# A change to a kernel

A Trainium2 kernel in raw Bass. Each change is traced through the code before it is run; then its result is given, and at the end why.

## The inputs

From the reference program:

~~~python
kernel_name = 'mk_macaron_d1_jaxref_r4_c71fda'
_drawn_inputs = setup_inputs
def setup_inputs(seed: int=0):
    np.random.seed(seed)
    _w = jnp.asarray
    def _L0_attn_setup():
        import jax, jax.numpy as jnp
        import numpy as np
        D_MODEL = 256
        key = jax.random.key(seed)
        kx, kq, kk, kv, ko = jax.random.split(key, 5)
        s = 1.0 / np.sqrt(D_MODEL)
        return {'x': jax.random.normal(kx, (4, 1024, D_MODEL), dtype=jnp.float32), 'W_q': jax.random.normal(kq, (D_MODEL, D_MODEL), dtype=jnp.float32) * s, 'W_k': jax.random.normal(kk, (D_MODEL, D_MODEL), dtype=jnp.float32) * s, 'W_v': jax.random.normal(kv, (D_MODEL, D_MODEL), dtype=jnp.float32) * s, 'W_o': jax.random.normal(ko, (D_MODEL, D_MODEL), dtype=jnp.float32) * s}
    _L0_attn_in = _L0_attn_setup()
    def _L0_ffn_setup():
        import jax, jax.numpy as jnp
        import numpy as np
        B, S, H, FF, E = (4, 1024, 256, 1024, 8)
        EPS = 1e-05
        key = jax.random.key(seed)
        ks = jax.random.split(key, 8)
        std = 0.02
        return {'x': jax.random.normal(ks[0], (B, S, H), jnp.float32), 'norm_weight': jnp.ones((H,), jnp.float32), 'router_w': jax.random.normal(ks[1], (E, H), jnp.float32) * std, 'router_b': jnp.zeros((E,), jnp.float32), 'fc1_w': jax.random.normal(ks[2], (E, FF, H), jnp.float32) * std, 'fc1_b': jnp.zeros((E, FF), jnp.float32), 'fc2_w': jax.random.normal(ks[3], (E, H, FF), jnp.float32) * std, 'fc2_b': jnp.zeros((E, H), jnp.float32)}
    _L0_ffn_in = _L0_ffn_setup()
    _d = {'L0_attn_x': _L0_attn_in['x'], 'L0_attn_W_q': _L0_attn_in['W_q'], 'L0_attn_W_k': _L0_attn_in['W_k'], 'L0_attn_W_v': _L0_attn_in['W_v'], 'L0_attn_W_o': _L0_attn_in['W_o'], 'L0_ffn_norm_weight': _L0_ffn_in['norm_weight'], 'L0_ffn_router_w': _L0_ffn_in['router_w'], 'L0_ffn_router_b': _L0_ffn_in['router_b'], 'L0_ffn_fc1_w': _L0_ffn_in['fc1_w'], 'L0_ffn_fc1_b': _L0_ffn_in['fc1_b'], 'L0_ffn_fc2_w': _L0_ffn_in['fc2_w'], 'L0_ffn_fc2_b': _L0_ffn_in['fc2_b']}
    _x0 = _d['L0_attn_x']
    _d['L0_attn_x'] = jax.random.normal(jax.random.fold_in(jax.random.key(seed), 1), (32, 512, 256), dtype=_x0.dtype)
    del _x0
    return _d
def setup_inputs(seed=0):
    import zlib
    import numpy as np
    out = dict(_drawn_inputs(seed))
    spreads = {'L0_ffn_norm_weight': (1.0, 0.2),
     'L0_ffn_router_b': (0.0, 0.525),
     'L0_ffn_fc1_b': (0.0, 0.276),
     'L0_ffn_fc2_b': (0.0, 0.1)}
    factors = {}
    for name, (base, spread) in spreads.items():
        noise = np.random.default_rng([zlib.crc32(name.encode()), seed]).standard_normal(out[name].shape)
        drawn = base * np.exp(spread * noise) if base else spread * noise
        out[name] = jnp.asarray(drawn.astype(out[name].dtype))
    for name, factor in factors.items():
        out[name] = (out[name] * factor).astype(out[name].dtype)
    return out
~~~

## The kernel

This version passes the check below. Parts that the changes do not touch are left out, as marked.

~~~python
from contextlib import ExitStack
import concourse.bass as bass
from concourse import mybir
from concourse.alu_op_type import AluOpType as ALU
F32 = mybir.dt.float32
F16 = mybir.dt.float16
BF16 = mybir.dt.bfloat16
I32 = mybir.dt.int32
U32 = mybir.dt.uint32
U8 = mybir.dt.uint8
I16 = mybir.dt.int16
ACT = mybir.ActivationFunctionType
AX = mybir.AxisListType
class Steps:
    def __init__(self, engine, sem):
        self.engine, self.sem, self.n = engine, sem, 0
    def done(self, instruction):
        instruction.then_inc(self.sem, 1)
        self.n = self.n + 1
    def sync(self):
        self.engine.wait_ge(self.sem, self.n)
    def link(self, instruction):
        self.done(instruction)
        self.sync()
# ... lines 25 to 31 stand in the diff
    NE, _, FF = fc1_t.shape
    CAP = T // NE
    NT = T // P
    KD = D // P
    KF = FF // P
    TG = S // P
    NG = T // S
    NC = CAP // S
    SLOTS = CAP // P
    FC1 = (2, 3, 7)
    EPS = 1e-5
    WS = 64.0
# ... lines 44 to 46 left out
    BITS = 30
    ROUNDS = ((BITS - 16) // 2, 4, 4)
# ... lines 49 to 53 left out
    RING = 4
    WIDE = 8
# ... lines 56 to 58 left out
    outf = out.rearrange("b s d -> (b s) d")
    x1_d = nc.dram_tensor("x1_d", [T, D], F32).ap()
    z_d = nc.dram_tensor("z_d", [T, D], F32).ap()
    gate_d = nc.dram_tensor("gate_d", [NE * T, 1], F32).ap()
    def group(d, g):
        return d.rearrange("(g j p) d -> g p j d", p=P, j=TG)[g]
# ... lines 65 to 67 left out
    with ctx:
        def sb(name, shape, dt, stack=ctx):
            return stack.enter_context(nc.sbuf_tensor(name, shape, dt))
        def sem(name):
            return ctx.enter_context(nc.semaphore(name))
# ... lines 73 to 75 left out
        ones = sb("ones", [P, P], F32)
        before = sb("before", [P, P], F32)
# ... lines 78 to 92 left out
        rb = sb("rb", [P, NE], F32)
# ... lines 94 to 96 left out
        rws = sb("rws", [P, KD, NE], F32)
# ... lines 98 to 100 left out
        g_l = sb("g_l", [P, KD, D], F16)
        m_h = sb("m_h", [P, KD, D], F16)
        m_l = sb("m_l", [P, KD, D], F16)
        logits = sb("logits", [P, NT, NE], F32)
# ... lines 105 to 111 stand in the diff
        w2_st = sb("w2_st", [P, KF, D], F32, ffn)
        b2_st = sb("b2_st", [P, D], F32, ffn)
        w1_h = sb("w1_h", [P, 2, KD, FF], F16, ffn)
# ... lines 115 to 171 left out
        keys = [sb("key_1", [P, NE * P], F16, rout), sb("key_2", [P, NE * P], F16, rout)]
        byte = sb("byte", [P, 2, NE * P], F16, rout)
        thr_m = sb("thr_m", [P, P], F32, rout)
# ... lines 175 to 198 stand in the diff
        rinv = sb("rinv", [P, TG], F32, att)
        att.close()
        ps = [ctx.enter_context(nc.psum_tensor(f"ps{i}", [P, 2, 512], F32)) for i in range(4)]
        def bank(i):
            return ps[i // 2][:, i % 2, :]
        s_phase = sem("s_phase")
        s_pool, s_dve, s_act = sem("s_pool"), sem("s_dve"), sem("s_act")
        s_const, s_small, s_split = sem("s_const"), sem("s_small"), sem("s_split")
        s_wst = sem("s_wst")
        s_gm, s_gmh = sem("s_gm"), sem("s_gmh")
        s_in = [sem(f"s_in{i}") for i in range(WIDE)]
        s_mv, s_scale, s_z = sem("s_mv"), sem("s_scale"), sem("s_z")
        s_zst = [sem("s_zst0"), sem("s_zst1")]
        s_x2st = [sem("s_x2st0"), sem("s_x2st1")]
        s_tp, s_th, s_tl = sem("s_tp"), sem("s_th"), sem("s_tl")
        s_lg, s_lge = sem("s_lg"), sem("s_lge")
# ... lines 215 to 235 left out
        s_ptp, s_pth, s_ptl = sem("s_ptp"), sem("s_pth"), sem("s_ptl")
        s_o, s_x2 = sem("s_o"), sem("s_x2")
# ... lines 238 to 249 stand in the diff
        ENGINES = 5
        def stage_end(engine, k):
# ... lines 252 to 254 left out
        def _(sp):
            steps = Steps(sp, None)
            for dst, src in ((nw[:, :], norm_w), (rb[:, :], router_b.rearrange("(a e) -> a e", a=1).broadcast_to([P, NE])),
                             (b1[:, :, :], fc1_b),
                             (rw[:, :, :], router_t.rearrange("(k p) e -> p k e", p=P))):
                sp.dma_start(dst, src).then_inc(s_small, 16)
            def attention_weights():
# ... lines 262 to 268 stand in the diff
                    g = WIDE * i + u
                    wait(sp, s_z, g - WIDE + 1)
                    sp.dma_start(xin[:, u], packed(xf, g)).then_inc(s_in[u], 16)
                    if on(g - LEAD):
                        z_out(g - LEAD, (u - LEAD) % 2)
            def z_out(g, v):
                sp.wait_ge(s_z, g + 1)
                sp.dma_start(packed(z_d, g), zz[:, v]).then_inc(s_zst[v], 16)
# ... lines 277 to 282 left out
            sp.dma_start(x1_d.rearrange("(a b) d -> a (b d)", b=8), xf.rearrange("(a b) d -> a (b d)", b=8)).then_inc(s_copy, 16)
            for u in range(2):
                sp.wait_ge(s_zst[u], 16 * (NG // 2))
            stage_end(sp, 1)
            def ffn_loads(layer):
                N0, E0 = layer * NC * NE, layer * NE
                LAST = NC * NE
                def w1_in(E):
                    wait(sp, s_w1, KD * E)
                    sp.dma_start(w1_st[:, :, :], fc1_t[E - E0].rearrange("(k p) f -> p k f", p=P)).then_inc(s_w1d, 16)
                def w2_in(E):
                    wait(sp, s_w2, 4 * E)
                    wait(sp, s_b2, E)
                    sp.dma_start(w2_st[:, :, :], fc2_t[E - E0].rearrange("(k p) d -> p k d", p=P)).then_inc(s_w2d, 16)
                    sp.dma_start(b2_st[:, :], fc2_b[E - E0].rearrange("(a d) -> a d", a=1).broadcast_to([P, D])).then_inc(s_b2d, 16)
                def columns(n):
                    wait(sp, s_h, KF * (n - 1))
                    for t in range(TG):
                        sp.wait_ge(s_xsl, TG * n + t + 1)
                        sp.dma_start_transpose(xt[:, n % 2, :, :, t * P:(t + 1) * P].rearrange("p h k s -> p (h k) s"),
                                               xs[:, t].rearrange("p h d -> p (h d)")).then_inc(s_xt[n % 2], 16)
# ... lines 304 to 306 left out
                sp.wait_ge(s_gate, layer + 1)
                sp.dma_start(gate_d.rearrange("(e t p) a -> t e (p a)", e=NE, p=P), gate[:, :, :]).then_inc(s_gate_d, 16)
# ... lines 309 to 319 left out
                            w2_in(ahead)
            ffn_loads(0)
# ... lines 322 to 344 stand in the diff
                    columns(zc[:, z % 3], zr, s_zc)
            x_in(0)
# ... lines 347 to 349 left out
            for u in range(2):
                sp.wait_ge(s_x2st[u], 16 * (NG // 2))
                sp.wait_ge(s_zst[u], 16 * NG)
# ... lines 353 to 356 left out
        def _(pool):
            steps = Steps(pool, s_pool)
# ... lines 359 to 378 left out
            pool.tensor_copy(one_two_three[:, :], iota_i[:, 1:4]).then_inc(s_const, 1)
            pool.iota(slot_row[:, :], pattern=[[1, SLOTS * P]], base=0, channel_multiplier=0, allow_small_or_imprecise_dtypes=True)
# ... lines 381 to 387 stand in the diff
                steps.link(pool.tensor_tensor(a, v, eps[:, 0:n, :], ALU.add))
                steps.link(pool.tensor_tensor(r, a, minus_half[:, 0:n, :], ALU.pow))
                steps.link(pool.tensor_tensor(q, v, r, ALU.mult))
# ... lines 391 to 403 stand in the diff
            def gate_sums(layer):
                pool.wait_ge(s_mask, layer + 1)
                steps.link(pool.tensor_tensor(gate[:, :, :], mask[:, :, :], p_r[:, :, :], ALU.mult))
# ... lines 407 to 411 left out
                pool.tensor_tensor(gsum[:, 0, :], gsum[:, 0, :], gsum[:, 1, :], ALU.add).then_inc(s_gsum, 1)
            def gates(layer):
                pool.wait_ge(s_ginv, layer + 1)
                pool.tensor_tensor(gate[:, :, :], gate[:, :, :], ginv[:, :].unsqueeze(1).broadcast_to([P, NE, P]), ALU.mult).then_inc(s_gate, 1)
            def ffn_rows(layer, rows, acc):
# ... lines 417 to 436 left out
                def scatter(n):
                    E, c = divmod(n, NC)
                    for t in range(TG):
# ... lines 440 to 443 left out
                        pool.indirect_dma_start(acc, bass.IndirectOffsetOnAxis(ap=tok[:, E % 2, k:k + 1].bitcast(U32), axis=0),
                                                ys[:, n % 2, t, :], None, compute_op=ALU.add).then_inc(s_sc[n % 2], 16)
# ... lines 446 to 460 left out
                pool.sem_inc(s_phase, 1)
            gate_sums(0)
# ... lines 463 to 483 stand in the diff
            gate_sums(1)
            ffn_rows(1, z_d, outf)
            pool.wait_ge(s_phase, ENGINES * 4)
        @block.scalar
        def _(act):
            steps = Steps(act, s_act)
            def copy(dst, src, **kw):
                return act.activation(dst, src, ACT.Copy, **kw)
# ... lines 492 to 496 left out
            copy(nbias[:, 0:1], nws[:, 0:1]).then_inc(s_split, 1)
            def attention_weights():
                act.wait_ge(s_gm, 1)
                for n, dst in enumerate((g_h, m_h)):
                    for k in range(KD):
                        last = copy(dst[:, k, :], bank(4 + n)[:, k * D:(k + 1) * D], scale=WS)
                last.then_inc(s_gmh, 1)
            def th(g, u):
                for k in range(KD):
                    act.wait_ge(s_tp, KD * g + (k + 1))
                    if k == 0:
                        wait(act, s_lg, g - 1)
                    copy(zt_h[:, u, k, :], ps[u][:, k, :]).then_inc(s_th, 1)
# ... lines 510 to 513 left out
            def scan_turns(i):
                for w in range(WIDE // 2):
                    act.wait_ge(s_scale, (WIDE // 2) * i + (w + 1))
                    for v in range(2):
                        g = WIDE * i + (2 * w + v)
                        wait(act, s_tp, KD * (g - 1))
                        wait(act, s_zst[v], 8 * WIDE * i + 16 * w)
                        normalise(zz[:, v], xin[:, 2 * w + v], (2 * w + v) % RING).then_inc(s_z, 1)
# ... lines 522 to 529 left out
            def route(layer):
# ... lines 531 to 535 left out
                for i in range(SEARCH):
                    part = (i >= ROUNDS[0]) + (i >= ROUNDS[0] + ROUNDS[1])
# ... lines 538 to 550 left out
            def ffn(layer):
# ... lines 552 to 558 left out
                def gelu(n, f):
# ... lines 560 to 564 left out
                    act.activation(hf[:, f % HF, :], bank(FC1[f % 3]), ACT.Gelu, bias=b1[:, e, f:f + 1],
                                   scale=1.0 / WS).then_inc(s_gelu, 1)
                    act.wait_ge(s_gelu, KF * n + f + 1)
                    copy(hid_h[:, n % 2, f, :], hf[:, f % HF, :], scale=HS).then_inc(s_hh, 1)
                def w1_hi(E, k):
# ... lines 570 to 572 left out
                    copy(w1_h[:, E % 2, k, :], w1_st[:, k, :], scale=nws[:, k:k + 1]).then_inc(s_w1h, 1)
                def w2_hi(E, h):
# ... lines 575 to 577 left out
                    part = slice(h * KF // 4, (h + 1) * KF // 4)
                    copy(w2_h[:, E % 2, part, :], w2_st[:, part, :], scale=WS).then_inc(s_w2h, 1)
                def y_out(n, t):
# ... lines 581 to 586 left out
                    copy(ys[:, n % 2, t, :], yb[:, t, :], scale=weight[:, E % 2, k:k + 1]).then_inc(s_ys, 1)
# ... lines 588 to 607 left out
                            if c == 2:
                                w2_hi(ahead, t)
# ... lines 610 to 629 stand in the diff
                    if q == 0:
                        wait(act, s_x2, TG * (a - 1))
# ... lines 632 to 645 stand in the diff
                    hi_half(s_u, f, u_h, s_uh, 0)
                if on(a):
                    pth(a, 0)
                    pth(a, 1)
# ... lines 650 to 664 stand in the diff
                    act.wait_ge(s_z, z + (NG + 1))
                    wait(act, s_zc, 16 * TG * z)
                    copy(zr[:, :, 0, :], zz[:, z % 2]).then_inc(s_zrh, 1)
# ... lines 668 to 674 stand in the diff
            route(1)
            ffn(1)
            stage_end(act, 4)
        @block.vector
        def _(dve):
            steps = Steps(dve, s_dve)
# ... lines 681 to 687 left out
            for k in range(KD):
                link(dve.tensor_tensor(rw_l[:, k, :], rws[:, k, :], rw_h[:, k, :], ALU.subtract))
            def attention_weights():
# ... lines 691 to 700 stand in the diff
                    last = dve.bn_aggr(mv[:, turn, t, :], bst[:, turn, t, :])
                return last
            def tl(g, u):
                for k in range(KD):
                    dve.wait_ge(s_th, KD * g + (k + 1))
                    dve.tensor_tensor(zt_l[:, u, k, :], ps[u][:, k, :], zt_h[:, u, k, :], ALU.subtract).then_inc(s_tl, 1)
            def group_logits(g, b, earlier=0):
                dve.wait_ge(s_lg, g + (earlier + 1))
                dve.scalar_tensor_tensor(logits[:, bass.ds(g * TG, TG), :], bank(b)[:, 0:TG * NE].rearrange("p (t e) -> p t e", t=TG), 1.0 / WS,
                                         rb[:, :].unsqueeze(1).broadcast_to([P, TG, NE]), ALU.mult, ALU.add).then_inc(s_lge, 1)
            def scan_turns(i):
                for w in range(WIDE // 2):
                    g = WIDE * i + 2 * w
                    wait(dve, s_scale, (WIDE // 2) * i + (w - 1))
                    for v in range(2):
                        dve.wait_ge(s_in[2 * w + v], 16 * i + 16)
                        last = stats(xin[:, 2 * w + v], (2 * w + v) % RING)
                    last.then_inc(s_mv, 1)
                    for v in range(2):
                        if on(g + v - 6):
                            group_logits(g + v - 6, 6 + v)
                        if on(g + v - 4):
# ... lines 723 to 733 stand in the diff
                mx, inv = rowv[:, 0, :], rowv[:, 1, :]
# ... lines 735 to 740 stand in the diff
                link(dve.tensor_reduce(mx, by_tile, AX.X, ALU.add))
                link(dve.reciprocal(inv, mx))
                dve.tensor_tensor(by_tile, by_tile, over_e(inv), ALU.mult).then_inc(s_route, 1)
# ... lines 744 to 749 left out
                for part in range(3):
                    floor = 0.0 if part == 0 else MARK
                    step = float(1 << (BITS - 2)) if part == 0 else 64.0
# ... lines 753 to 755 left out
                    dve.memset(cut[:, rounds % 2:rounds % 2 + 1], 0.5 - (floor + 3.0 * step) / whole).then_inc(s_cut, 1)
# ... lines 757 to 761 left out
                    for i in range(ROUNDS[part]):
# ... lines 763 to 778 left out
                        if not final:
                            dve.scalar_tensor_tensor(cut[:, rounds % 2:rounds % 2 + 1], cut_unit[:, :], passed[:, :], next_cut[:, :],
                                                     ALU.mult, ALU.add).then_inc(s_cut, 1)
# ... lines 782 to 784 left out
                    if part < 2:
                        at = found_f[:, :]
                        if part == 0:
                            link(dve.tensor_copy(thr[:, :], at))
                            at = thr[:, :].bitcast(F32)
# ... lines 790 to 839 left out
            def count_slots(E, q):
# ... lines 841 to 846 left out
                part = slice(q * (SLOTS // NC), (q + 1) * (SLOTS // NC))
# ... lines 848 to 857 left out
            def ffn(layer):
# ... lines 859 to 872 left out
                def b2_rows(E):
                    dve.wait_ge(s_b2d, 16 * (E + 1))
                    dve.tensor_scalar(b2_now[:, E % 2], b2_st[:, :], YS, None, ALU.mult).then_inc(s_b2, 1)
                def y_bias(n, t):
# ... lines 877 to 880 left out
                    dve.tensor_tensor(yb[:, t, :], bank(4 + t % 2)[:, 0:D], b2_now[:, n // NC % 2], ALU.add).then_inc(s_yb, 1)
                def w2_lo(E, h):
                    dve.wait_ge(s_w2h, 4 * E + h + 1)
                    part = slice(h * KF // 4, (h + 1) * KF // 4)
                    dve.scalar_tensor_tensor(flat(w2_l[:, E % 2, part, :]), flat(w2_st[:, part, :]), WS, flat(w2_h[:, E % 2, part, :]),
                                             ALU.mult, ALU.subtract).then_inc(s_w2, 1)
# ... lines 887 to 920 left out
                            if c == 3:
                                w2_lo(ahead, t)
# ... lines 923 to 933 stand in the diff
                                  pt_h[:, q % 2, 0:P * (q + 1)], ALU.subtract).then_inc(s_ptl, 1)
            def residual(a, q, v, ring):
# ... lines 936 to 949 stand in the diff
                    if q == 0:
                        wait(dve, s_prob, TG * a)
                    link(dve.tensor_reduce(nmax[:, q:q + 1], bank(q)[:, 0:P * (q + 1)], AX.X, ALU.max, negate=True))
# ... lines 953 to 959 stand in the diff
                    wait(dve, s_scale2, r - 1)
                    stats(x2[:, r % 2], 2 + r % 2).then_inc(s_mv2, 1)
# ... lines 962 to 969 stand in the diff
                    ptl(a, 0)
                    ptl(a, 1)
                if on(f):
                    lo_half(s_uh, f, u_l, u_h, s_ul, 1)
                if on(a):
                    residual(a, 0, v, ring)
# ... lines 976 to 988 stand in the diff
            for c in range(NG + DEPTH):
                att_turn(c)
# ... lines 991 to 995 left out
        def _(pe):
            def split3(dst, lhs, rhs, first=True, last=True):
                (lh, ll), (rh, rl) = lhs, rhs
                pe.matmul(dst, lh, rh, start=first, stop=False)
                pe.matmul(dst, lh, rl, start=False, stop=False)
# ... lines 1001 to 1013 stand in the diff
                return z.rearrange("d (p j) -> d j p", j=TG)[:, t]
            def transposes(dst, src, done, free, tokens=in_tiles):
                for k in range(KD):
# ... lines 1017 to 1019 left out
                    last.then_inc(done, 1)
            def logit_products(b, hi, lo):
                for t in range(TG):
                    for k in range(KD):
                        for n, (a, w) in enumerate(((hi, rw_h), (hi, rw_l), (lo, rw_h))):
                            last = pe.matmul(bank(b)[:, t * NE:(t + 1) * NE], a[:, k, t * P:(t + 1) * P], w[:, k, :],
                                             start=(k == 0 and n == 0), stop=(k == KD - 1 and n == 2))
                return last
            pe.wait_ge(s_split, 1)
            def tz(g, v):
                pe.wait_ge(s_z, g + 1)
                transposes(ps[v], zz[:, v], s_tp, lambda k: wait(pe, s_tl, KD * (g - 2) + (k + 1)), in_runs)
            def lg(g, v):
                pe.wait_ge(s_tl, KD * (g + 1))
                wait(pe, s_lge, g - 1)
                logit_products(6 + v, zt_h[:, v], zt_l[:, v]).then_inc(s_lg, 1)
# ... lines 1036 to 1039 left out
                    if on(g - 1):
                        lg(g - 1, (u - 1) % 2)
            for i in range(NG // RING):
# ... lines 1043 to 1048 stand in the diff
                pe.wait_ge(s_route, 3 * layer + 2)
                for b in range(NT // PER):
                    last = pe.transpose(ps[1][:, b // 4, (b % 4) * P:(b % 4 + 1) * P], logits[:, b * PER:(b + 1) * PER, :].rearrange("p t e -> p (t e)"), ident[:, :])
# ... lines 1052 to 1055 left out
                for i in range(SEARCH):
                    pe.wait_ge(s_cnt, SEARCH * layer + i + 1)
                    pe.wait_ge(s_signs, SEARCH * layer + i + 1)
                    pe.matmul(bank(4)[:, 0:3], same_expert[:, :], count[:, :], start=True, stop=True).then_inc(s_tot, 1)
                pe.wait_ge(s_route, 3 * layer + 3)
                pe.transpose(bank(5)[:, 0:P], thr_m[:, :], ident[:, :]).then_inc(s_trp, 1)
# ... lines 1062 to 1064 left out
                pe.matmul(bank(5)[:, P + NE:P + 2 * NE], before[:, :], per_expert[:, EQUAL, :], start=True, stop=True).then_inc(s_trp, 1)
                pe.wait_ge(s_aux, 2 * layer + 2)
                pe.matmul(bank(5)[:, P + 2 * NE:P + 3 * NE], before[:, :], per_expert[:, CHOSEN, :], start=True, stop=True).then_inc(s_trp, 1)
            def ffn(layer):
# ... lines 1069 to 1081 left out
                def fc2(n, t):
# ... lines 1083 to 1088 left out
                    dst = bank(4 + t % 2)[:, 0:D]
                    for f in range(KF):
                        cols = slice(t * P, (t + 1) * P)
# ... lines 1092 to 1118 left out
            def scores(a, v, q):
# ... lines 1120 to 1122 left out
                dst = bank(q)[:, 0:P * (q + 1)]
                for k in range(KD):
                    cols = slice(q * P, (q + 1) * P)
                    split3(dst, (u_h[:, k, cols], u_l[:, k, cols]),
                           (zc[:, v, 0, k, 0:P * (q + 1)], zc[:, v, 1, k, 0:P * (q + 1)]), k == 0, False)
                pe.matmul(bank(q)[:, P * q:P * (q + 1)], ident_b[:, :], causal[:, :], start=False, stop=True).then_inc(s_s, 1)
            def pt(a, q):
# ... lines 1130 to 1136 stand in the diff
            def values(a, q):
# ... lines 1138 to 1146 stand in the diff
                pe.wait_ge(s_zc, 16 * TG * (f + 1))
                wait(pe, s_vl, KD * (f - 1) + (m + 1))
                for k in range(KD):
# ... lines 1150 to 1155 stand in the diff
                    for k in range(KD):
                        cols = slice(t * P, (t + 1) * P)
                        last = split3(ps[2][:, h, (t % 2) * D:(t % 2 + 1) * D], (zc[:, f % 3, 0, k, cols], zc[:, f % 3, 1, k, cols]),
# ... lines 1159 to 1165 stand in the diff
                if on(f):
                    u_part(f, 0)
                if on(a):
# ... lines 1169 to 1179 left out
                    pt(a, 3)
                    values(a, 2)
                if on(f):
# ... lines 1183 to 1193 stand in the diff
            route(1)
            ffn(1)
            stage_end(pe, 4)
def kernel(L0_attn_x, L0_attn_W_q, L0_attn_W_k, L0_attn_W_v, L0_attn_W_o, L0_ffn_norm_weight, L0_ffn_router_w,
# ... lines 1198 to 1201 left out
    def lay(a):
        return np.ascontiguousarray(a)
    experts, ff, _ = L0_ffn_fc1_w.shape
    arrays = {
        "x": lay(L0_attn_x),
# ... lines 1207 to 1212 stand in the diff
        "router_b": lay(L0_ffn_router_b),
        "fc1_t": lay(np.asarray(L0_ffn_fc1_w).transpose(0, 2, 1)),
        "fc1_b": lay(np.asarray(L0_ffn_fc1_b).reshape(experts, ff // 128, 128).transpose(2, 0, 1)),
# ... lines 1216 to 1221 left out
    macaron(nc, out=out, **args)
    r = run_bass_kernel_spmd(nc, [arrays], core_ids=[0])
    return r.results[0]["out"]
~~~

## The check

Each version is built for the chip and then run in the instruction-level simulator with its race detector on. The run must end, and the outputs must be finite and agree with the reference within bounds. A version can fail by a data race, a semaphore race, a deadlock, NaN or inf, wrong values, a read of memory that it has not written, or a refusal by the build. The simulator fills memory that was never written with NaN and refuses most reads of bytes that still belong to an earlier tile.

## Change 1, to the kernel above

~~~diff
--- before.py
+++ after.py
@@ -25,7 +25,7 @@
 def wait(engine, sem, value):
     if value > 0:
         engine.wait_ge(sem, value)
-def macaron(nc, x, wq, wk, wv, wo_t, norm_w, router_t, router_b, fc1_t, fc1_b, fc2_t, fc2_b, out):
+def macaron(nc, x, wq, wk, wv, wo, wo_t, norm_w, router_t, router_b, fc1_t, fc1_b, fc2_t, fc2_b, out):
     P = 128
     B, S, D = x.shape
     T = B * S
@@ -105,7 +105,10 @@
         mv = sb("mv", [P, RING, TG, 2], F32)
         bst = sb("bst", [P, RING, TG, 6], F32)
         nt = sb("nt", [P, 7, RING, TG], F32)
-        zs = sb("zs", [P, RING, TG], F32)
+        zs = sb("zs", [P, WIDE + 2, TG], F32)
+        r16 = sb("r16", [P, KD, 2, NE], F32)
+        r16_h = sb("r16_h", [P, KD, 2, NE], F16)
+        r16_l = sb("r16_l", [P, KD, 2, NE], F16)
         zb = sb("zb", [P, RING, TG], F32)
         ffn = ExitStack()
         w1_st = sb("w1_st", [P, KD, FF], F32, ffn)
@@ -175,24 +178,25 @@
         rout.close()
         ffn.close()
         att = ExitStack()
-        wst = sb("wst", [P, 4, KD, D], F32, att)
+        wst = sb("wst", [P, 5, KD, D], F32, att)
+        wo_r = sb("wo_r", [P, KD, NE], F32, att)
         xin = sb("xin", [P, WIDE, TG, D], F32, att)
+        xa = sb("xa", [P, WIDE, TG, D + NE], F32, att)
+        sigma = sb("sigma", [P, TG], F32, att)
         zz = sb("zz", [P, 2, TG, D], F32, att)
         zt_h = sb("zt_h", [P, 2, KD, S], F16, att)
         zt_l = sb("zt_l", [P, 2, KD, S], F16, att)
         u_h = sb("u_h", [P, KD, S], F16, att)
         u_l = sb("u_l", [P, KD, S], F16, att)
-        v_h = sb("v_h", [P, 2, TG, D], F16, att)
-        v_l = sb("v_l", [P, 2, TG, D], F16, att)
+        v_h = sb("v_h", [P, 2, TG, D + NE], F16, att)
+        v_l = sb("v_l", [P, 2, TG, D + NE], F16, att)
         pr = sb("pr", [P, TG, S], F32, att)
         pt_h = sb("pt_h", [P, 2, S], F16, att)
         pt_l = sb("pt_l", [P, 2, S], F16, att)
-        x2 = sb("x2", [P, 2, TG, D], F32, att)
+        x2 = sb("x2", [P, 2, TG, D + NE], F32, att)
         z2 = sb("z2", [P, 2, TG, D], F32, att)
         zr = sb("zr", [P, TG, 2, D], F16, att)
         zc = sb("zc", [P, 3, 2, KD, S], F16, att)
-        z2r = sb("z2r", [P, TG, 2, D], F16, att)
-        z2c = sb("z2c", [P, 2, 2, KD, S], F16, att)
         nmax = sb("nmax", [P, TG], F32, att)
         nbias = sb("nbias", [P, TG], F32, att)
         rsum = sb("rsum", [P, 2, TG], F32, att)
@@ -238,12 +242,13 @@
         s_u, s_uh, s_ul = sem("s_u"), sem("s_uh"), sem("s_ul")
         s_v, s_vh, s_vl = sem("s_v"), sem("s_vh"), sem("s_vl")
         s_zrh, s_zrl, s_zc = sem("s_zrh"), sem("s_zrl"), sem("s_zc")
-        s_z2h, s_z2l, s_z2c = sem("s_z2h"), sem("s_z2l"), sem("s_z2c")
+        s_rr, s_rrd = sem("s_rr"), sem("s_rrd")
+        s_zrw, s_vrh, s_fin = sem("s_zrw"), sem("s_vrh"), sem("s_fin")
         s_aux, s_trp = sem("s_aux"), sem("s_trp")
         s_mv2, s_scale2, s_z2 = sem("s_mv2"), sem("s_scale2"), sem("s_z2")
         def on(g):
             return 0 <= g < NG
-        DEPTH = 7
+        DEPTH = 6
         def flat(t):
             return t.rearrange("p a b -> p (a b)")
         block = ctx.enter_context(nc.Block())
@@ -262,7 +267,8 @@
                 for dst, src in ((wst[:, 0], wq.rearrange("(k p) e -> p k e", p=P)),
                                  (wst[:, 1], wk.rearrange("(k p) e -> p k e", p=P)),
                                  (wst[:, 2], wv.rearrange("(k p) e -> p k e", p=P)),
-                                 (wst[:, 3], wo_t.rearrange("(k p) e -> p k e", p=P))):
+                                 (wst[:, 3], wo_t.rearrange("(k p) e -> p k e", p=P)),
+                                 (wst[:, 4], wo.rearrange("(k p) e -> p k e", p=P))):
                     sp.dma_start(dst, src).then_inc(s_wst, 16)
             def scan_turns(i):
                 for u in range(WIDE):
@@ -322,23 +328,21 @@
             stage_end(sp, 2)
             def x_in(c):
                 wait(sp, s_x2, TG * (c - WIDE + 1))
-                sp.dma_start(xin[:, c % WIDE], group(x1_d, c)).then_inc(s_in[c % WIDE], 16)
+                sp.dma_start(xa[:, c % WIDE, :, 0:D], group(x1_d, c)).then_inc(s_in[c % WIDE], 16)
             def columns(dst, src, done):
                 for t in range(TG):
                     sp.dma_start_transpose(dst[:, :, :, t * P:(t + 1) * P].rearrange("p h k s -> p (h k) s"),
                                            src[:, t].rearrange("p h d -> p (h d)")).then_inc(done, 16)
             def att_turn(c):
-                z, r, d = c - 1, c - 5, c - 6
+                z, r = c - 1, c - 5
                 if on(c + 2):
                     x_in(c + 2)
                 if on(r):
                     sp.wait_ge(s_x2, TG * (r + 1))
-                    sp.dma_start(group(outf, r), x2[:, r % 2]).then_inc(s_x2st[r % 2], 16)
-                if on(d):
-                    sp.wait_ge(s_z2l, d + 1)
-                    wait(sp, s_lg, NG + d - 1)
-                    columns(z2c[:, d % 2], z2r, s_z2c)
-                    sp.dma_start(group(z_d, d), z2[:, d % 2]).then_inc(s_zst[d % 2], 16)
+                    sp.dma_start(group(outf, r), x2[:, r % 2, :, 0:D]).then_inc(s_x2st[r % 2], 16)
+                if on(r - 1):
+                    sp.wait_ge(s_z2, r)
+                    sp.dma_start(group(z_d, r - 1), z2[:, (r - 1) % 2]).then_inc(s_zst[(r - 1) % 2], 16)
                 if on(z):
                     sp.wait_ge(s_zrl, z + 1)
                     wait(sp, s_s, TG * (z - 2))
@@ -381,7 +385,7 @@
             pool.iota(slot_id[:, :], pattern=[[P, SLOTS]], base=0, channel_multiplier=1, allow_small_or_imprecise_dtypes=True)
             pool.iota(first_row[:, :, 0], pattern=[[T, NE]], base=0, channel_multiplier=0, allow_small_or_imprecise_dtypes=True)
             pool.iota(tile_at[:, :], pattern=[[0, NE]], base=0, channel_multiplier=P, allow_small_or_imprecise_dtypes=True)
-            def row_factors(at, n):
+            def row_factors(at, n, zat):
                 m, v = mv[:, at:at + n, :, 0], mv[:, at:at + n, :, 1]
                 a, r, q, q2, c, r2, minus_m = (nt[:, k, at:at + n, :] for k in range(7))
                 steps.done(pool.tensor_tensor(minus_m, m, minus_one[:, 0:n, :], ALU.mult))
@@ -391,13 +395,13 @@
                 steps.link(pool.tensor_tensor(q2, q, r, ALU.mult))
                 steps.link(pool.tensor_tensor(c, q2, eps[:, 0:n, :], ALU.add))
                 steps.link(pool.tensor_tensor(r2, c, minus_half[:, 0:n, :], ALU.pow))
-                steps.link(pool.tensor_tensor(zs[:, at:at + n, :], r, r2, ALU.mult))
-                return pool.tensor_tensor(zb[:, at:at + n, :], minus_m, zs[:, at:at + n, :], ALU.mult)
+                steps.link(pool.tensor_tensor(zs[:, zat:zat + n, :], r, r2, ALU.mult))
+                return pool.tensor_tensor(zb[:, at:at + n, :], minus_m, zs[:, zat:zat + n, :], ALU.mult)
             def scan_turns(i):
                 for w in range(WIDE // 2):
                     pool.wait_ge(s_mv, (WIDE // 2) * i + (w + 1))
                     wait(pool, s_z, WIDE * i + 2 * (w - 1))
-                    row_factors(2 * w % RING, 2).then_inc(s_scale, 1)
+                    row_factors(2 * w % RING, 2, 2 * w % RING).then_inc(s_scale, 1)
             for i in range(NG // WIDE):
                 scan_turns(i)
             stage_end(pool, 1)
@@ -463,21 +467,20 @@
             ffn_rows(0, z_d, x1_d)
             pool.wait_ge(s_phase, ENGINES * 2)
             def att_turn(c):
-                z, r, d = c - 1, c - 5, c - 6
-                if on(d):
-                    pool.wait_ge(s_z2h, d + 1)
-                    pool.tensor_tensor(z2r[:, :, 1, :], z2[:, d % 2], z2r[:, :, 0, :], ALU.subtract).then_inc(s_z2l, 1)
+                z, r = c - 1, c - 5
                 if on(r):
                     pool.wait_ge(s_mv2, r + 1)
                     wait(pool, s_z2, r - 1)
-                    row_factors(2 + r % 2, 1).then_inc(s_scale2, 1)
+                    wait(pool, s_fin, r - 1)
+                    row_factors(2 + r % 2, 1, WIDE + r % 2).then_inc(s_scale2, 1)
                 if on(z):
                     pool.wait_ge(s_zrh, z + 1)
                     pool.tensor_tensor(zr[:, :, 1, :], zz[:, z % 2], zr[:, :, 0, :], ALU.subtract).then_inc(s_zrl, 1)
                 if on(c):
                     pool.wait_ge(s_mv, c + (NG // 2 + 1))
                     wait(pool, s_z, c + (NG - 1))
-                    row_factors(c % 2, 1).then_inc(s_scale, 1)
+                    wait(pool, s_lge, c + (NG - WIDE + 1))
+                    row_factors(c % 2, 1, c % WIDE).then_inc(s_scale, 1)
             for c in range(NG + DEPTH):
                 att_turn(c)
             stage_end(pool, 3)
@@ -610,20 +613,27 @@
             route(0)
             ffn(0)
             stage_end(act, 2)
-            v_flat_h = v_h.rearrange("p v (h t) d -> p v h (t d)", h=KD)
             def hi_half(ready, n, dst, done, k):
                 act.wait_ge(ready, KD * n + (k + 1))
                 copy(dst[:, k, :], bank(4 + k)).then_inc(done, 1)
+            def v_hi(n, h):
+                act.wait_ge(s_v, KD * n + (h + 1))
+                copy(v_h[:, n % 2, 2 * h:2 * h + 2, 0:D], bank(4 + h).rearrange("p (t d) -> p t d", d=D)).then_inc(s_vh, 1)
+            def v_router_hi(n):
+                act.wait_ge(s_zrw, n + 1)
+                wait(act, s_o, TG * (n - 1))
+                products = bank(7)[:, 0:2 * TG * NE].rearrange("p (t two e) -> p t two e", two=2, e=NE)
+                copy(v_h[:, n % 2, :, D:D + NE], products[:, :, 1, :]).then_inc(s_vrh, 1)
             def pth(a, q):
                 act.wait_ge(s_ptp, TG * a + (q + 1))
                 wait(act, s_o, TG * a + (q - 1))
                 copy(pt_h[:, q % 2, 0:P * (q + 1)], bank(6 + q % 2)[:, 0:P * (q + 1)]).then_inc(s_pth, 1)
-            def rows(dst, src, at, part):
+            def rows(dst, src, at, zat, part):
                 for t in part:
-                    last = act.activation(dst[:, t, :], src[:, t, :], ACT.Identity, bias=zb[:, at, t:t + 1], scale=zs[:, at, t:t + 1])
+                    last = act.activation(dst[:, t, :], src[:, t, 0:D], ACT.Identity, bias=zb[:, at, t:t + 1], scale=zs[:, zat, t:t + 1])
                 return last
             def att_turn(c):
-                z, f, a, r, d = c - 1, c - 3, c - 4, c - 5, c - 6
+                z, f, a, r = c - 1, c - 3, c - 4, c - 5
                 def exponent(q):
                     act.wait_ge(s_max, TG * a + (q + 1))
                     wait(act, s_ptp, TG * (a - 1) + (q + 1))
@@ -632,14 +642,10 @@
                     act.activation(pr[:, q, 0:P * (q + 1)], bank(q)[:, 0:P * (q + 1)], ACT.Exp,
                                    bias=nbias[:, q:q + 1], scale=SCORE, accum_out=rsum[:, a % 2, q:q + 1]).then_inc(s_prob, 1)
                 if on(a):
-                    hi_half(s_v, a, v_flat_h[:, a % 2], s_vh, 1)
+                    v_hi(a, 1)
+                    v_router_hi(a)
                     exponent(0)
                     exponent(1)
-                if on(d):
-                    act.wait_ge(s_z2, d + 1)
-                    wait(act, s_z2c, 16 * TG * d)
-                    copy(z2r[:, :, 0, :], z2[:, d % 2]).then_inc(s_z2h, 1)
-                if on(a):
                     exponent(2)
                     exponent(3)
                 if on(f):
@@ -650,15 +656,15 @@
                 if on(z):
                     act.wait_ge(s_scale, z + (NG // 2 + 1))
                     wait(act, s_zrl, z - 1)
-                    rows(zz[:, z % 2], xin[:, z % WIDE], z % 2, (0, 1))
+                    rows(zz[:, z % 2], xa[:, z % WIDE], z % 2, z % WIDE, (0, 1))
                 if on(f):
                     hi_half(s_u, f, u_h, s_uh, 1)
                 if on(a):
                     pth(a, 2)
                 if on(z):
-                    rows(zz[:, z % 2], xin[:, z % WIDE], z % 2, (2, 3)).then_inc(s_z, 1)
+                    rows(zz[:, z % 2], xa[:, z % WIDE], z % 2, z % WIDE, (2, 3)).then_inc(s_z, 1)
                 if on(f):
-                    hi_half(s_v, f, v_flat_h[:, f % 2], s_vh, 0)
+                    v_hi(f, 0)
                 if on(a):
                     pth(a, 3)
                 if on(z):
@@ -668,7 +674,7 @@
                 if on(r):
                     act.wait_ge(s_scale2, r + 1)
                     wait(act, s_zst[r % 2], 16 * (NG // 2) + 16 * (r // 2))
-                    rows(z2[:, r % 2], x2[:, r % 2], 2 + r % 2, range(TG)).then_inc(s_z2, 1)
+                    rows(z2[:, r % 2], x2[:, r % 2], 2 + r % 2, WIDE + r % 2, range(TG)).then_inc(s_z2, 1)
             for c in range(NG + DEPTH):
                 att_turn(c)
             stage_end(act, 3)
@@ -691,10 +697,24 @@
                 dve.wait_ge(s_gmh, 1)
                 for n, (lo, hi) in enumerate(((g_l, g_h), (m_l, m_h))):
                     for k in range(KD):
-                        dve.scalar_tensor_tensor(lo[:, k, :], bank(4 + n)[:, k * D:(k + 1) * D], WS, hi[:, k, :], ALU.mult, ALU.subtract)
+                        last = dve.scalar_tensor_tensor(lo[:, k, :], bank(4 + n)[:, k * D:(k + 1) * D], WS, hi[:, k, :],
+                                                        ALU.mult, ALU.subtract)
+                last.then_inc(s_rrd, 1)
+            def router_columns(step):
+                dve.wait_ge(s_rr, step)
+                if step == 1:
+                    for k in range(KD):
+                        last = dve.scalar_tensor_tensor(r16[:, k, 0, :], bank(4)[:, 0:NE], -1.0 / D, rws[:, k, :], ALU.mult, ALU.add)
+                elif step == 2:
+                    last = dve.tensor_copy(wo_r[:, :, :], bank(4)[:, NE:NE + KD * NE].rearrange("p (k e) -> p k e", k=KD))
+                else:
+                    link(dve.tensor_copy(r16[:, :, 1, :], bank(4)[:, 4 * NE:4 * NE + KD * NE].rearrange("p (k e) -> p k e", k=KD)))
+                    link(dve.tensor_copy(r16_h[:, :, :, :], r16[:, :, :, :]))
+                    last = dve.tensor_tensor(r16_l[:, :, :, :], r16[:, :, :, :], r16_h[:, :, :, :], ALU.subtract)
+                last.then_inc(s_rrd, 1)
             def stats(src, turn):
                 for t in range(TG):
-                    steps.done(dve.bn_stats(bst[:, turn, t, :], src[:, t, :]))
+                    steps.done(dve.bn_stats(bst[:, turn, t, :], src[:, t, 0:D]))
                 steps.sync()
                 dve.sem_inc(s_passed[1], 1)
                 for t in range(TG):
@@ -723,11 +743,15 @@
                             tl(g + v - 4, v)
             for i in range(NG // WIDE):
                 scan_turns(i)
-            attention_weights()
+                if i == 1:
+                    attention_weights()
+                if i > 1:
+                    router_columns(i - 1)
             for g in range(NG, NG + 6):
                 group_logits(g - 6, 6 + g % 2)
                 if g < NG + 4:
                     tl(g - 4, g % 2)
+            router_columns(3)
             stage_end(dve, 1)
             def route(layer):
                 by_tile = logits[:, :, :]
@@ -735,6 +759,7 @@
                 dve.tensor_copy(counts[:, :, P - 1], tile_at[:, :])
                 over_e = lambda ap: ap.unsqueeze(2).broadcast_to([P, NT, NE])
                 dve.wait_ge(s_lge, NG * (layer + 1))
+                wait(dve, s_fin, NG * layer)
                 link(dve.tensor_reduce(mx, by_tile, AX.X, ALU.max))
                 dve.tensor_tensor(by_tile, by_tile, over_e(mx), ALU.subtract).then_inc(s_route, 1)
                 dve.wait_ge(s_exp, layer + 1)
@@ -923,11 +948,27 @@
             route(0)
             ffn(0)
             stage_end(dve, 2)
-            v_flat_h = v_h.rearrange("p v (h t) d -> p v h (t d)", h=KD)
-            v_flat_l = v_l.rearrange("p v (h t) d -> p v h (t d)", h=KD)
             def lo_half(ready, n, dst, hi, done, k):
                 dve.wait_ge(ready, KD * n + (k + 1))
                 dve.tensor_tensor(dst[:, k, :], bank(4 + k), hi[:, k, :], ALU.subtract).then_inc(done, 1)
+            def v_lo(n, h):
+                dve.wait_ge(s_vh, KD * n + (h + 1))
+                part = slice(2 * h, 2 * h + 2)
+                dve.tensor_tensor(v_l[:, n % 2, part, 0:D], bank(4 + h).rearrange("p (t d) -> p t d", d=D), v_h[:, n % 2, part, 0:D],
+                                  ALU.subtract).then_inc(s_vl, 1)
+            def router_products(n):
+                products = bank(7)[:, 0:2 * TG * NE].rearrange("p (t two e) -> p t two e", two=2, e=NE)
+                link(dve.reciprocal(sigma[:, :], zs[:, n % WIDE, :]))
+                dve.wait_ge(s_vrh, n + 1)
+                dve.scalar_tensor_tensor(xa[:, n % WIDE, :, D:D + NE], products[:, :, 0, :], 1.0 / WS,
+                                         sigma[:, :].unsqueeze(2).broadcast_to([P, TG, NE]), ALU.mult, ALU.mult)
+                dve.tensor_tensor(v_l[:, n % 2, :, D:D + NE], products[:, :, 1, :], v_h[:, n % 2, :, D:D + NE], ALU.subtract).then_inc(s_lge, 1)
+            def second_logits(n):
+                dve.wait_ge(s_scale2, n + 1)
+                rows = slice(n * TG, (n + 1) * TG)
+                link(dve.tensor_tensor(logits[:, rows, :], x2[:, n % 2, :, D:D + NE],
+                                       zs[:, WIDE + n % 2, :].unsqueeze(2).broadcast_to([P, TG, NE]), ALU.mult))
+                dve.tensor_tensor(logits[:, rows, :], logits[:, rows, :], rb[:, :].unsqueeze(1).broadcast_to([P, TG, NE]), ALU.add).then_inc(s_fin, 1)
             def ptl(a, q):
                 dve.wait_ge(s_pth, TG * a + (q + 1))
                 dve.tensor_tensor(pt_l[:, q % 2, 0:P * (q + 1)], bank(6 + q % 2)[:, 0:P * (q + 1)],
@@ -936,14 +977,16 @@
                 if q == 0:
                     wait(dve, s_z2, a - 1)
                     wait(dve, s_x2st[v], 16 * (a // 2))
+                    wait(dve, s_fin, a - 1)
+                    dve.wait_ge(s_lge, NG + a + 1)
                     dve.wait_ge(s_prob, TG * (a + 1))
                     link(dve.tensor_scalar(rinv[:, :], rsum[:, v, :], WS, None, ALU.mult))
                     link(dve.reciprocal(rinv[:, :], rinv[:, :]))
                 dve.wait_ge(s_o, TG * a + (q + 1))
-                dve.scalar_tensor_tensor(x2[:, v, q, :], bank(q)[:, 0:D], rinv[:, q:q + 1], xin[:, ring, q, :],
+                dve.scalar_tensor_tensor(x2[:, v, q, :], bank(q)[:, 0:D + NE], rinv[:, q:q + 1], xa[:, ring, q, :],
                                          ALU.mult, ALU.add).then_inc(s_x2, 1)
             def att_turn(c):
-                f, a, r, l = c - 3, c - 4, c - 5, c - 7
+                f, a, r = c - 3, c - 4, c - 5
                 v, ring = a % 2, a % WIDE
                 def biases(q):
                     dve.wait_ge(s_s, TG * a + (q + 1))
@@ -953,7 +996,8 @@
                     dve.tensor_scalar(nbias[:, q:q + 1], nmax[:, q:q + 1], SCORE, None, ALU.mult).then_inc(s_max, 1)
                 if on(a):
                     biases(0)
-                    lo_half(s_vh, a, v_flat_l[:, v], v_flat_h[:, v], s_vl, 1)
+                    router_products(a)
+                    v_lo(a, 1)
                     biases(1)
                 if on(r):
                     dve.wait_ge(s_x2, TG * (r + 1))
@@ -962,8 +1006,8 @@
                 if on(a):
                     biases(2)
                     biases(3)
-                if on(l):
-                    group_logits(l, 7, NG)
+                if on(r - 1):
+                    second_logits(r - 1)
                 if on(f):
                     lo_half(s_uh, f, u_l, u_h, s_ul, 0)
                 if on(a):
@@ -976,13 +1020,13 @@
                     ptl(a, 2)
                     residual(a, 1, v, ring)
                 if on(f):
-                    lo_half(s_vh, f, v_flat_l[:, f % 2], v_flat_h[:, f % 2], s_vl, 0)
+                    v_lo(f, 0)
                 if on(a):
                     ptl(a, 3)
                 if on(c):
                     dve.wait_ge(s_in[c % WIDE], 16 * (NG // WIDE + c // WIDE + 1))
                     wait(dve, s_scale, c + (NG // 2 - 1))
-                    stats(xin[:, c % WIDE], c % 2).then_inc(s_mv, 1)
+                    stats(xa[:, c % WIDE], c % 2).then_inc(s_mv, 1)
                 if on(a):
                     residual(a, 2, v, ring)
                     residual(a, 3, v, ring)
@@ -1001,13 +1045,27 @@
                 return pe.matmul(dst, ll, rh, start=False, stop=last)
             pe.wait_ge(s_const, 1)
             def attention_weights():
-                pe.wait_ge(s_wst, 16 * 4)
+                pe.wait_ge(s_wst, 16 * 5)
                 for a, c, b in ((0, 1, 4), (2, 3, 5)):
                     for m in range(KD):
                         for k in range(KD):
                             last = pe.matmul(bank(b)[:, m * D:(m + 1) * D], wst[:, a, k, m * P:(m + 1) * P], wst[:, c, k, :],
                                              start=(k == 0), stop=(k == KD - 1))
                 last.then_inc(s_gm, 1)
+            def router_columns(step):
+                pe.wait_ge(s_rrd, step)
+                if step == 1:
+                    for k in range(KD):
+                        last = pe.matmul(bank(4)[:, 0:NE], ones[:, :], rws[:, k, :], start=(k == 0), stop=(k == KD - 1))
+                for m in range(KD):
+                    for k in range(KD):
+                        if step == 2:
+                            last = pe.matmul(bank(4)[:, (1 + m) * NE:(2 + m) * NE], wst[:, 4, k, m * P:(m + 1) * P], r16[:, k, 0, :],
+                                             start=(k == 0), stop=(k == KD - 1))
+                        if step == 3:
+                            last = pe.matmul(bank(4)[:, (4 + m) * NE:(5 + m) * NE], wst[:, 2, k, m * P:(m + 1) * P], wo_r[:, k, :],
+                                             start=(k == 0), stop=(k == KD - 1))
+                last.then_inc(s_rr, 1)
             def in_tiles(z, t):
                 return z[:, t * P:(t + 1) * P]
             def in_runs(z, t):
@@ -1043,6 +1101,9 @@
                 scan_turns(i)
                 if i == 0:
                     attention_weights()
+                if i in (4, 6):
+                    router_columns(i // 2 - 1)
+            router_columns(3)
             lg(NG - 1, (NG - 1) % 2)
             stage_end(pe, 1)
             def route(layer):
@@ -1130,7 +1191,7 @@
                 pe.wait_ge(s_prob, TG * a + (q + 1))
                 wait(pe, s_ptl, TG * a + (q - 1))
                 if q == 1:
-                    wait(pe, s_lge, a + (NG - 2))
+                    wait(pe, s_lge, a + (NG + 1))
                 for k in range(q + 1):
                     last = pe.transpose(bank(6 + q % 2)[:, k * P:(k + 1) * P], pr[:, q, k * P:(k + 1) * P], ident[:, :])
                 last.then_inc(s_ptp, 1)
@@ -1138,9 +1199,10 @@
                 pe.wait_ge(s_ptl, TG * a + q + 1)
                 if q == 0:
                     pe.wait_ge(s_vl, KD * (a + 1))
+                    pe.wait_ge(s_lge, NG + a + 1)
                 for k in range(q + 1):
                     cols = slice(k * P, (k + 1) * P)
-                    last = split3(bank(q)[:, 0:D], (pt_h[:, q % 2, cols], pt_l[:, q % 2, cols]), (v_h[:, a % 2, k, :], v_l[:, a % 2, k, :]),
+                    last = split3(bank(q)[:, 0:D + NE], (pt_h[:, q % 2, cols], pt_l[:, q % 2, cols]), (v_h[:, a % 2, k, :], v_l[:, a % 2, k, :]),
                                   k == 0, k == q)
                 last.then_inc(s_o, 1)
             def u_part(f, m):
@@ -1150,6 +1212,14 @@
                     last = split3(ps[2][:, m, :], (g_h[:, k, m * P:(m + 1) * P], g_l[:, k, m * P:(m + 1) * P]),
                                   (zc[:, f % 3, 0, k, :], zc[:, f % 3, 1, k, :]), k == 0, k == KD - 1)
                 last.then_inc(s_u, 1)
+            def router_products(f):
+                for t in range(TG):
+                    for k in range(KD):
+                        for n, (half, w) in enumerate(((0, r16_h), (0, r16_l), (1, r16_h))):
+                            last = pe.matmul(bank(7)[:, 2 * t * NE:2 * (t + 1) * NE], zc[:, f % 3, half, k, t * P:(t + 1) * P],
+                                             w[:, k].rearrange("p two e -> p (two e)"),
+                                             start=(k == 0 and n == 0), stop=(k == KD - 1 and n == 2))
+                last.then_inc(s_zrw, 1)
             def v_part(f, h):
                 pe.wait_ge(s_ul, KD * f + (h + 1))
                 for t in (2 * h, 2 * h + 1):
@@ -1159,7 +1229,7 @@
                                       (m_h[:, k, :], m_l[:, k, :]), k == 0, k == KD - 1)
                 last.then_inc(s_v, 1)
             def att_turn(c):
-                f, a, l = c - 3, c - 4, c - 6
+                f, a = c - 3, c - 4
                 if on(a):
                     for q in range(TG):
                         scores(a, a % 3, q)
@@ -1183,11 +1253,9 @@
                     v_part(f, 1)
                 if on(a):
                     values(a, 3)
-                if on(l):
-                    pe.wait_ge(s_ptl, TG * min(a + 1, NG))
-                    pe.wait_ge(s_z2c, 16 * TG * (l + 1))
-                    pe.wait_ge(s_lge, NG + l)
-                    logit_products(7, z2c[:, l % 2, 0], z2c[:, l % 2, 1]).then_inc(s_lg, 1)
+                if on(f):
+                    wait(pe, s_ptl, TG * (a + 1))
+                    router_products(f)
             for c in range(NG + DEPTH):
                 att_turn(c)
             stage_end(pe, 3)
@@ -1207,6 +1275,7 @@
         "wq": lay(L0_attn_W_q),
         "wk": lay(L0_attn_W_k),
         "wv": lay(L0_attn_W_v),
+        "wo": lay(L0_attn_W_o),
         "wo_t": lay(np.asarray(L0_attn_W_o).T),
         "norm_w": lay(np.asarray(L0_ffn_norm_weight).reshape(-1, 128).T),
         "router_t": lay(np.asarray(L0_ffn_router_w).T),
~~~

### Trace

1. Hunks in order.
- Signature and `arrays`: new input `wo`.
- `zs` grows to 10 slots; new `r16`, `r16_h`, `r16_l`.
- `att` stack: `wst` has 5 slabs; new `wo_r`, `xa`, `sigma`; `v_h`, `v_l`, `x2` widen to D+NE = 264; `z2r`, `z2c` are removed.
- New semaphores `s_rr`, `s_rrd`, `s_zrw`, `s_vrh`, `s_fin`; DEPTH becomes 6.
- sp: fifth weight load, `x_in` into `xa`, `z_d` store waits `s_z2`.
- pool: `row_factors` takes `zat`; new waits on `s_fin`, `s_lge`.
- act: `v_hi`, `v_router_hi` (bank 7), `rows` with `zat`.
- dve: `router_columns` (bank 4), `router_products`, `second_logits`, `v_lo`, wider `residual`; `attention_weights` moves to i == 1.
- pe: `router_columns`, `router_products` (bank 7), wider `values`, changed waits.

2. Constants. T = 16384, TG = 4, NG = 32, KD = 2, NE = 8, WIDE = 8, RING = 4. The dve scan loop runs i = 0..3, the pe scan loop i = 0..7.

3. Space. Added per partition: `xa` 8·4·264·4 = 33792 B, `wst` 2048 B, `v_h`/`v_l` 256 B, `x2` 256 B, small tiles about 500 B. Removed: `z2r` 4096 B, `z2c` 8192 B. Net about +24.5 KiB. The printed `att` tiles come to about 33+33+10+8+8+4+8.3+8+4+8.3+8+4+12 ≈ 149 KiB. The persistent tiles are partly left out, so the total cannot be formed; the printed ones (`logits` 4 KiB, `g`/`m` 4 KiB) are small.

4. `s_rrd` and `s_rr` chain. dve increments `s_rrd` to 1 at the end of `attention_weights` (i = 1). pe waits 1 at its i = 4, writes `bank(4)[:, 0:8]` and sets `s_rr` = 1. dve after scan 2 waits `s_rr` 1, writes `r16[:, k, 0]`, `s_rrd` = 2. pe at i = 6 writes columns 8:24, `s_rr` = 2. dve after scan 3 copies `wo_r`, `s_rrd` = 3. pe step 3 writes columns 32:48, `s_rr` = 3, and dve's last call reads them. Every bank 4 access alternates through these waits. Act's reads of banks 4 and 5 precede `s_gmh`, which dve waited on before increment 1.

5. Does that chain deadlock? pe trip i covers g = 4i..4i+3, and `lg(g-1)` waits `s_tl` ≥ KD·g.
- pe reaching the end of i = 4 needs `tl(18)`. dve does `tl(g+v-4)`, and scan 2 (g to 23) covers up to 19, before its `s_rr` 1 wait. `s_rrd` 1 came after scan 1.
- The end of i = 6 needs `tl(26)`, done in dve scan 3 (up to 27), before the wait on `s_rr` 2. `tz(27)` needs `s_z` 28, which of dve's work needs nothing later than scan 3.
- pe i = 7 ends with `lg(30)`, needing `tl(30)`. dve's tail follows its step 2, which pe satisfied at i = 6. Tail order: g = 32 `group_logits(26)`, `tl(28)`; g = 33 `(27)`, `tl(29)`; g = 34 `(28)`, `tl(30)`; g = 35 `(29)`, `tl(31)`; then `(30)`, `(31)`. pe step 3 needs only `s_rrd` 3, given earlier, then `lg(31)` follows. No cycle forms.

6. Accumulation flags in bank 4 and bank 7. Each group starts with `start=True` and finishes before the next starts; the Trainium skill, PSUM — Partial Sum Buffer, states that the start clears bits and leaves data, so the earlier columns stay readable.

7. Does `xa` alias `xin` lifetimes? Both are separate tensors. `xa[..., D:D+NE]` is written by dve `router_products(a)` before `residual(a, ...)` reads it in the same turn. That write carries no increment, but the next instruction increments `s_lge`, and `residual` waits `s_lge` ≥ NG+a+1 on dve. The Vector queue is in order, so this closes the read.

8. Bank 7 writers and readers. pe `router_products(f)` at the end of turn c waits `s_ptl` ≥ 4(a+1), the last read of `pt(a,3)` in bank 7; act's `pth(a,3)` precedes that `ptl`. Readers of the previous products (f−1 = a): act `v_router_hi(a)` then dve, ending in `s_lge` = NG+a+1, on which pe waited at `pt(a,1)` and `values(a,0)`. First trip: c = 3, f = 0, a = −1, no wait, and bank 7 is idle since the stage end. c = 4, f = 1, a = 0: waits `s_ptl` 4. dve reads bank 7 only after `s_vrh` n+1, so act and dve do not collide.

9. Does the attention turn deadlock? Turn c on act: `v_hi(a,1)` needs `s_v` 2a+2 from pe's previous turn; `v_router_hi(a)` needs `s_zrw` a+1, also from the previous turn, and `s_o` 4(a−1). dve: `biases(0)`, then `router_products(a)` needs `s_vrh`, available. Pool at c waits `s_lge` ≥ c+25, that is `router_products(c−8)`, long done. Pool's `s_fin` r−1 means `second_logits(r−2)`, done in dve turn c−1. `residual` waits `s_fin` a−1, meaning `second_logits(a−2)`, which runs earlier in the same turn (r−1 = c−6 = a−2). Last turn c = 37: r−1 = 31, so `s_fin` reaches 32 and the store of z 31 is issued. Act's wait on `s_zst` for r needs the store of r−2, issued by sp in turn c−1 after `s_z2` r−1. Acyclic.

10. `v_h` router columns, slot n%2: overwrite waits `s_o` ≥ 4(n−1), all of `values(n−2)`. `v_l` follows through `s_vrh`. pe reads after `s_lge` NG+a+1.

11. `zs[:, n % WIDE]` read by dve `reciprocal(sigma)`. The read is issued before the `s_vrh` wait. Pool wrote slot n and incremented `s_scale` to NG/2+n+1. dve in turn n+2 waited `s_scale` ≥ (n+2)+15 = n+17 = NG/2+n+1 under `on(c)`. For n = 30, 31, turn n+2 is off; there the order comes through `biases(0)`: `s_s` follows pe scores, which follow `s_zc`, `s_zrl`, act's `rows` and `s_scale`. Ordered. Overwrite by pool at c = n+8 waits `s_lge` NG+n+1.

12. `sigma` and `logits`. `sigma` is linked before its read; its next write is separated by later links. `second_logits` overwrites `logits` after stage 2; `route(1)` waits `s_fin` 32 and `s_lge` 64 (32+32). `x2` router columns are read after `s_scale2`, downstream of `s_x2`.

13. Removed waits. `s_z2c` protected nothing left. `z2` readers are now only the store, guarded by `s_zst`. `zc` slot f%3 is newly read at the end of pe turn f+3; sp overwrites it for z = f+3 after `s_s` ≥ 4(f+1), scores of a = f in turn f+4, later in pe matmul order.

14. Values. With R = `rws` (WS scale) and C the column centring, r16[0] = C·R. Logits·WS = zs2·(x2·C R), x2 = x + P·V/WS. x·CR = sigma·(z·CR), since C removes the mean; `xa` holds it over WS. Step 2: `wst[4]`ᵀ·R with `wst[4]` = wo as [k, m] gives wo_r[m] = Σ_k wo[k,m]·R[k]. From `m_h`: M = wvᵀ·wo_t, so M[d,e] = Σ_j wv[j,d]·wo_t[j,e]. M·R needs Σ_e wo_t[j,e]·R[e] = Σ_e wo[e,j]·R[e], which step 2 gives; step 3 applies wvᵀ. Scale WS matches `m_h`, and `rinv` divides it out. Consistent.

15. Weighing. No fault was followed to a failure. The riskiest new access is pe's `router_products` write into bank 7, closed by `wait(pe, s_ptl, TG * (a + 1))` and the `s_lge` wait in `values`. Remaining risks are SBUF space and routing sensitivity. A pass is forecast.

Verdict before the run: it passes the check (chance of passing: 66 in 100).

### Result

The version passed the check. It also gave the right result on a Trainium2 chip.

## Why change 1 passed

A near version failed with a data race:

~~~text
PsumBankConflict: PSUM bank conflict (core 0): DVE READ(ps3) and the earlier Activation READ(ps3) both use PSUM bank 7, partitions 0-31, and nothing orders them: the earlier instruction is Activation instruction #1066 and engine DVE is only synchronized with Activation instructions through #1063.
Prior Instruction I-8043 : ACT Activation wait:S[s_zrw]>=1 out=[dt.float16@v_h_set+256:[[2112, 128], [264, 4], [1, 8]]] in=[dt.float32@ps3_set+520:[[1024, 128], [16, 4], [1, 8]], 0, 1, 0] func=ActivationFunctionType.Copy  update:S[s_vrh]++1
[cut]
~~~

From that version to this one (the hunks that bear on the fault; 4 others are left out):

~~~diff
--- before.py
+++ after.py
@@ -955,9 +959,8 @@
             def router_products(n):
                 products = bank(7)[:, 0:2 * TG * NE].rearrange("p (t two e) -> p t two e", two=2, e=NE)
-                dve.wait_ge(s_zrw, n + 1)
                 link(dve.reciprocal(sigma[:, :], zs[:, n % WIDE, :]))
+                dve.wait_ge(s_vrh, n + 1)
                 dve.scalar_tensor_tensor(xa[:, n % WIDE, :, D:D + NE], products[:, :, 0, :], 1.0 / WS,
                                          sigma[:, :].unsqueeze(2).broadcast_to([P, TG, NE]), ALU.mult, ALU.mult)
-                dve.wait_ge(s_vrh, n + 1)
                 dve.tensor_tensor(v_l[:, n % 2, :, D:D + NE], products[:, :, 1, :], v_h[:, n % 2, :, D:D + NE], ALU.subtract).then_inc(s_lge, 1)
             def second_logits(n):
~~~

The place most exposed is PSUM bank 7 in the attention turns. After pe's `router_products` fills it, two engines read it: act's `v_router_hi` copies `products[:, :, 1, :]` into `v_h`, and dve's `router_products` reads `products[:, :, 0, :]` into `xa`, then `products[:, :, 1, :]` for `v_l`.

The rule comes from the Trainium skill, PSUM — Partial Sum Buffer: two engines on one bank and quadrant collide, reads against reads and disjoint columns included. The message applies the same rule.

The line that keeps it right is `dve.wait_ge(s_vrh, n + 1)`, placed above dve's first read of `products`. Act's copy increments `s_vrh` on completion and itself waited on `s_zrw`, so the order is pe write, act read, dve reads.

In the near version dve waited only on `s_zrw` before the read into `xa`, and the `s_vrh` wait stood one instruction later. Both engines were released by the same increment. The message names the act side: I-8043, `wait:S[s_zrw]>=1`, writing `v_h_set+256`, updating `s_vrh`, which is `v_router_hi(0)`. The dve side is cut; it is likely the `scalar_tensor_tensor` into `xa`, the only bank 7 read above that wait.

The trace in hindsight. Step 8 decided it: "dve reads bank 7 only after `s_vrh` n+1" is the order the near version lacked. Step 15 ranked pe's write into bank 7 riskiest; the run points to the read pair instead.

Step 7 holds: the `s_lge` wait closes the read, and the in-order Vector queue extends it to the write into `xa`, which carries no increment of its own. Step 3 counts `xin` as 33 KiB where it is 32, so "≈ 149 KiB" should be about 148; its net of "+24.5 KiB" is about 24.5 thousand bytes, or 24 KiB. Step 14 writes R in step 2 where the code passes `r16[:, k, 0, :]`, which is C·R; its conclusion stands.

Step 8 placed `pt(a,1)` and `values(a,0)` in partly left-out pe lines. The result settles the space and routing doubts.

To carry over. When a change has two engines read one matmul result in one PSUM bank and quadrant, check that the second engine's first read of it is ordered after the first engine's read, for instance by a wait on the first engine's completion semaphore, and not merely after the matmul, even where the columns are disjoint.
